# A change to a kernel

A Trainium2 kernel in raw Bass. Each change is traced through the code before it is run; then its result is given, and at the end why.

## The inputs

The reference program's inputs, by name, type and shape:

~~~text
x: float32 [3125, 64]
src: int32 [103125]
dst: int32 [103125]
edge_attr_64: float32 [103125, 64]
edge_attr_9: float32 [103125, 9]
L0_gnn_Wq: float32 [64, 64]
L0_gnn_bq: float32 [64]
L0_gnn_Wk: float32 [64, 64]
L0_gnn_bk: float32 [64]
L0_gnn_Wv: float32 [64, 64]
L0_gnn_bv: float32 [64]
L0_gnn_Wo: float32 [64, 64]
L0_gnn_bo: float32 [64]
L0_gnn_Wf: float32 [64, 64]
L0_gnn_bf: float32 [64]
L0_gnn_gamma: float32 [64]
L0_gnn_beta: float32 [64]
L1_gnn_Wq: float32 [64, 128]
L1_gnn_Cqk: float32 [64, 9, 128]
L1_gnn_Cv: float32 [64, 9, 128]
L1_gnn_k_w1: float32 [64, 64]
L1_gnn_k_b1: float32 [64]
L1_gnn_k_w2: float32 [64, 128]
L1_gnn_k_b2: float32 [128]
L1_gnn_v_w1: float32 [64, 64]
L1_gnn_v_b1: float32 [64]
L1_gnn_v_w2: float32 [64, 128]
L1_gnn_v_b2: float32 [128]
L1_gnn_W_out: float32 [128, 64]
L1_gnn_W_self: float32 [64, 64]
L1_gnn_gamma: float32 [64]
L1_gnn_beta: float32 [64]
~~~

## The kernel

This version passes the check below. Parts that the changes do not touch are left out, as marked.

~~~python
from contextlib import ExitStack
import concourse.bass as bass
from concourse import mybir
from concourse.alu_op_type import AluOpType as ALU
F32 = mybir.dt.float32
F32R = mybir.dt.float32r
BF16 = mybir.dt.bfloat16
I32 = mybir.dt.int32
I16 = mybir.dt.int16
ACT = mybir.ActivationFunctionType
AX = mybir.AxisListType
P = 128
N = 3125
D = 64
E = 103125
S = 9
H0, DH = 4, 16
H1 = 8
O1 = H1 * DH
NP, NJ = 125, 25
Q = 4
ST = Q * P
NST = -(-E // ST)
CH = 16
TC = 51
NT = CH * TC
EP = NT * P
U = TC * P
PAD = N
NTE = -(-E // P)
NTR = NST * Q
BIG = 1.5e38
LN_EPS = BN_EPS = 1e-5
# ... lines 34 to 36 left out
ML = P + 4
def need(eng, sem, n):
    if not isinstance(n, int) or n > 0:
        eng.wait_ge(sem, n)
def pipelined(eng, stages, depth=2):
    most, least = max(a for _, a in stages), min(a for _, a in stages)
    def step(it, i, b):
        for f, a in stages:
            if not isinstance(i, int) or 0 <= i + a < NST:
                f(it + (b + a) // depth, i + a, (b + a) % depth)
    first = max(1, -(-(depth - least) // depth))
    end = (NST - 1 - max(most, 0)) // depth
    for i in range(-max(most, 0), depth * first):
        step(i // depth, i, i % depth)
    with eng.Fori(first, end) as it:
        for b in range(depth):
            step(it, it * depth + b, b)
    for i in range(depth * end, NST - least):
        step(i // depth, i, i % depth)
def unrolled(stages, depth=2):
    most, least = max(a for _, a in stages), min(a for _, a in stages)
    for i in range(-most, NST - least):
        for f, a in stages:
            if 0 <= i + a < NST:
                f((i + a) // depth, i + a, (i + a) % depth)
def uses(b, depth):
    return (NST - b + depth - 1) // depth
class Chain:
    def __init__(self, eng, sem):
        self.eng, self.sem, self.n = eng, sem, 0
    def __call__(self, ins):
        ins.then_inc(self.sem, 1)
        self.n += 1
        self.eng.wait_ge(self.sem, self.n)
def bcast(ap, axis, n):
    ap = ap.unsqueeze(axis)
    shape = list(ap.shape)
    shape[axis] = n
    return ap.broadcast_to(shape)
def gnn(nc, x, src, dst, ea64, ea9, Wq0, bq0, Wk0, bk0, Wv0, bv0, Wo0, bo0, Wf0, bf0, g0, be0,
        Wq1, Cqk, Cv, kw1, kb1, kw2, kb2, vw1, vb1, vw2, vb2, Wout, Wself, g1, be1, out):
    ctx = ExitStack()
    def sb(name, shape, dt=F32, where=None):
        return (where or ctx).enter_context(nc.sbuf_tensor(name, shape, dt))
    def sem(name):
        return ctx.enter_context(nc.semaphore(name))
    def dram(name, shape, dt=F32):
        return nc.dram_tensor(name, shape, dt, kind="Internal").ap()
    with ctx:
# ... lines 86 to 106 left out
        bank = [ctx.enter_context(nc.psum_tensor(f"bank{k}", [P, 512], F32)) for k in range(8)]
        ident = sb("ident", [P, P])
# ... lines 109 to 137 left out
        W_SEM = sem("weights_loaded")
        def layer_norm(dve, step, src_ap, cen, sq, st, var_ready, std_ready, k):
            step(dve.tensor_reduce(st[:, 0, :], src_ap, AX.X, ALU.add))
            step(dve.tensor_scalar(st[:, 0, :], st[:, 0, :], 1.0 / D, None, ALU.mult))
            step(dve.tensor_tensor(cen, src_ap, bcast(st[:, 0, :], 2, D), ALU.subtract))
            step(dve.tensor_tensor(sq, cen, cen, ALU.mult))
            step(dve.tensor_reduce(st[:, 1, :], sq, AX.X, ALU.add))
            dve.tensor_scalar(st[:, 1, :], st[:, 1, :], 1.0 / D, LN_EPS, ALU.mult, ALU.add)\
               .then_inc(var_ready, 1)
            dve.wait_ge(std_ready, k)
            step(dve.reciprocal(st[:, 3, :], st[:, 2, :]))
            step(dve.tensor_tensor(cen, cen, bcast(st[:, 3, :], 2, D), ALU.mult))
        def roots(act, st, var_ready, std_ready, k):
            act.wait_ge(var_ready, k)
            nc.scalar.activation(st[:, 2, :], st[:, 1, :], ACT.Sqrt).then_inc(std_ready, 1)
        ph = ExitStack()
        with ph:
            def tsb(name, shape, dt=F32):
                return sb(name, shape, dt, ph)
            ones = tsb("ones", [P, P])
            row_l = tsb("row_l", [P, P])
            C = tsb("C", [P, 5, 2 * O1])
# ... lines 160 to 197 left out
            FILL_BEFORE = 17
# ... lines 199 to 226 left out
            with nc.Block() as block:
# ... lines 228 to 243 left out
                def _(act):
                    act.wait_ge(w2z, 3)
                    for a, b in loads0:
                        act.dma_start(a, b).then_inc(w0_in, 16)
                @block.gpsimd
                def _(pool):
# ... lines 250 to 254 left out
                    pool.memset(W1_odd[:, :], 0.0).then_inc(w2z, 1)
                    pool.memset(ident[:, :], 0.0).then_inc(poolc, 1)
                    pool.memset(row_l[:, :], 0.0).then_inc(poolc, 1)
                    pool.memset(ones[:, :], 1.0).then_inc(poolc, 1)
# ... lines 259 to 271 left out
                def _(dve):
                    step = Chain(dve, down_steps)
                    dve.wait_ge(near_in, 32)
                    step(dve.tensor_tensor(down[:, :], near[:, 0, :], near[:, 1, :], ALU.is_gt))
                    dve.tensor_reduce(downs[:, :], down[:, :], AX.X, ALU.add).then_inc(down_ready, 1)
                    dve.wait_ge(down_mm, 1)
                    step(dve.tensor_copy(unsorted[:, :], bank[0][:, 0:1]))
                @block.tensor
                def _(pe):
                    pe.wait_ge(poolc, 3)
                    pe.wait_ge(down_ready, 1)
                    nc.tensor.matmul(bank[0][:, 0:1], ones[:, :], downs[:, :], start=True, stop=True)\
                             .then_inc(down_mm, 1)
            sort_ph = ExitStack()
            with sort_ph:
                W = 1875
                all_dst = sb("all_dst", [NP, W], I32, sort_ph)
                below = sb("below", [NP, W], F32, sort_ph)
                part = sb("part", [NP, NJ], F32, sort_ph)
# ... lines 291 to 300 left out
                before = sb("before", [P, P], F32, sort_ph)
# ... lines 302 to 308 left out
                def sort_sem(name):
                    sort_sems.append(nc.alloc_semaphore(name=name))
                    return sort_sems[-1]
# ... lines 312 to 318 left out
                with nc.Block() as block:
                    @block.sync
                    def _(sp):
                        with sp.If(sp.value_load(unsorted[0:1, 0:1]) > 0):
# ... lines 323 to 330 left out
                            def load(t, n):
                                sp.wait_ge(tile_free, t + 1)
                                of_tile = dst_tab[bass.ds(t, 1), :]
                                sp.dma_start(dcol_i[:, :], of_tile.rearrange("a p -> p a"),
                                             allow_slow_non_contiguous=True).then_inc(tile_in, 16)
                                sp.dma_start(drow_i[:, :], of_tile.broadcast_to([P, P])).then_inc(tile_in, 16)
                                sp.dma_start(scol_i[:, :], src_tab[bass.ds(t, 1), :].rearrange("a p -> p a"),
                                             allow_slow_non_contiguous=True)\
                                  .then_inc(tile_in, 16)
                                sp.dma_start(rows64[0:n, :], ea64[bass.ds(t * P, n), :]).then_inc(tile_in, 16)
                                sp.dma_start(rows9[0:n, :], ea9[bass.ds(t * P, n), :]).then_inc(tile_in, 16)
# ... lines 342 to 378 left out
                    def _(dve):
                        with dve.If(dve.value_load(unsorted[0:1, 0:1]) > 0):
# ... lines 381 to 383 left out
                            with dve.Fori(0, E // W) as c:
                                dve.wait_ge(chunk_in, 16 * c + 16)
                                for j in range(NJ):
                                    dve.tensor_scalar(below[:, :], all_dst[:, :], node_n[:, j:j + 1], 0.0, ALU.is_le,
                                                      ALU.add, accum_out=part[:, j:j + 1]).then_inc(count_step, 1)
                                    dve.wait_ge(count_step, c * (NJ + 1) + j + 2)
                                dve.tensor_tensor(begin[:, :], begin[:, :], part[:, :], ALU.add).then_inc(count_step, 1)
                                dve.wait_ge(count_step, c * (NJ + 1) + NJ + 2)
                                dve.sem_inc(chunk_read, 1)
# ... lines 393 to 397 left out
                                def done(n):
                                    dve.wait_ge(place_step, t * ops + n)
# ... lines 400 to 417 left out
            with nc.Block() as block:
# ... lines 419 to 458 left out
                def _(act):
                    for n in range(2):
                        for half in range(2):
# ... lines 462 to 464 left out
                            nc.scalar.activation(dest[:, 512 * half:512 * half + w],
                                                 bank[2 * n + half][:, 0:w], ACT.Copy).then_inc(tpose_out, 1)
                    for half in range(2):
                        act.wait_ge(last_mm, half + 1)
                        w = 512 if half == 0 else NT - 512
                        nc.scalar.activation(lastrow[:, 512 * half:512 * half + w], bank[half][:, 0:w],
                                             ACT.Copy).then_inc(tpose_out, 1)
                    roots(act, st, var1, std1, 1)
                    for g, (a, b) in enumerate(hT_groups):
                        act.wait_ge(hT_mm, g + 1)
                        nc.scalar.activation(hT[0:D, a * NP:b * NP], bank[4 + g % 2][0:D, 0:(b - a) * NP],
                                             ACT.Copy).then_inc(hT_out, 1)
                    for g, (a, b) in enumerate(pj_groups):
                        act.wait_ge(proj_mm, g + 1)
                        nc.scalar.activation(kvq[:, a:b, :].rearrange("p a d -> p (a d)"),
                                             bank[6 + g % 2][0:NP, 0:(b - a) * 3 * D], ACT.Copy).then_inc(proj_out, 1)
                    act.wait_ge(W_SEM, n_weights)
                @block.gpsimd
# ... lines 483 to 595 left out
        TAIL = E - (NST - 1) * ST
        def load_rows(sp, i, t, a, got, got_tail):
            if not isinstance(i, int) or i < NST - 1:
                sp.dma_start(t, a[bass.ds(i * ST, ST), :].rearrange("(q p) d -> p q d", p=P)).then_inc(got, 16)
                return
            lo, q, n = i * ST, TAIL // P, TAIL % P
            sp.dma_start(t[:, 0:q, :], a[lo:lo + q * P, :].rearrange("(q p) d -> p q d", p=P)).then_inc(got, 16)
            sp.dma_start(t[0:n, q, :], a[lo + q * P:E, :]).then_inc(got_tail, 16)
        def load_either(sp, turn, flag, i, t, given, ordered, got, got_tail):
            sp.sem_inc(turn, 1)
            with sp.If(flag > 0):
                load_rows(sp, i, t, ordered, got, got_tail)
            with sp.Else():
                load_rows(sp, i, t, given, got, got_tail)
        def dst_rows(i):
            return dst16_tab[bass.ds(i * Q, Q), :].rearrange("q p -> (q p)").unsqueeze(0).broadcast_to([P, ST])
        ph = ExitStack()
        with ph:
            RING = 4
# ... lines 615 to 628 left out
            def edge_sem(name):
                edge_sems.append(nc.alloc_semaphore(name=name))
                return edge_sems[-1]
# ... lines 632 to 645 left out
            with nc.Block() as block:
                @block.gpsimd
                def _(pool):
                    def gather(it, i, b):
                        need(pool, feat_ready, i - RING + 1)
                        for q in range(Q):
                            pool.indirect_dma_start(
                                kv[b][:, q, :], None, kv0_tab,
                                bass.IndirectOffsetOnAxis(ap=src_i[:, i * Q + q:i * Q + q + 1], axis=0))\
                                .then_inc(kv_got[b], 16)
                    pool.memset(zq[:, :], 0.0).then_inc(zq_set, 1)
                    unrolled([(gather, 0)], RING)
# ... lines 658 to 661 left out
                    def load_q(it, i, b):
                        need(sp, qe_mm, i - RING + 1)
                        sp.dma_start(qs[b][:, :, :], q0_edge[bass.ds(i * ST, ST), :].rearrange(
                            "(q p) d -> p q d", p=P)).then_inc(qs_in[b], 16)
                    def load_ef(it, i, b):
                        need(sp, ef_mm, i - RING + 1)
                        load_either(sp, sp_turn, flag, i, ef[b][:, :, :], ea64, ea64_s, ef_in[b], ef_tail)
                    def fill_q1(it, i, b):
                        sp.dma_start(q1_edge[bass.ds(i * ST, ST), :].rearrange("(p n) d -> p (n d)", p=P), zq[:, :])\
                          .then_inc(q1_filled, 16)
                    def store_w(it, i, b):
                        sp.wait_ge(w_out, i * 2 + 2)
                        sp.dma_start(w_tab[bass.ds(i, 1)].rearrange("a p o -> p (a o)"),
                                     wsb[b][:, :, :].rearrange("p q o -> p (q o)")).then_inc(w_put[b], 16)
# ... lines 676 to 680 left out
                def _(act):
                    def take_dst(it, i, b):
                        need(act, spread_mm, i - 1)
                        nc.scalar.activation(dcol[b % 2][:, :], dst_e[:, bass.ds(i * Q, Q)], ACT.Copy).then_inc(dcol_set, 1)
                    def turned(it, i, b):
                        act.wait_ge(ef_mm, i + 1)
                        need(act, hid_mm, i - 1)
                        nc.scalar.activation(efT[b % 2][:, :], bank[4][:, 0:2 * P], ACT.Copy).then_inc(efT_out, 1)
                    def hidden(it, i, b):
                        act.wait_ge(hid_mm, i + 1)
                        need(act, w_mm, i * 2 - 2)
                        nc.scalar.activation(hid[b % 2][:, :, :].rearrange("o (h r) e -> o h r e", r=2),
                                             bank[5][:, :].rearrange("o (r h e) -> o h r e", r=2, h=2),
                                             ACT.Relu, bias=b1[:, 0:1]).then_inc(hid_out, 1)
                    def score(it, i, b):
                        act.wait_ge(score_ready, i + 1)
                        need(act, sum_mm, i - 1)
                        nc.scalar.activation(feat[b % 2][:, :, D:F0], sc[:, :, :], ACT.Exp).then_inc(exp_done, 1)
                    def sums(it, i, b):
                        act.wait_ge(sum_mm, i + 1)
                        need(act, rows_out[b], it * 16)
                        nc.scalar.activation(rows[b][:, :, :].rearrange("p q f -> p (q f)"),
                                             bank[2 + b % 2][:, 0:Q * F0], ACT.Copy).then_inc(rows_cp, 1)
                    def store(it, i, b):
                        act.wait_ge(rows_cp, i + 1)
                        act.dma_start(sum0_edge[bass.ds(i * ST, ST), :].rearrange("(q p) d -> p q d", p=P),
                                      rows[b][:, :, :]).then_inc(rows_out[b], 16)
# ... lines 708 to 711 left out
                def _(dve):
                    def build(it, i, b):
                        dve.wait_ge(spread_mm, i + 1)
                        need(dve, sum_mm, i - RING + 1)
                        dve.tensor_tensor(same[b][:, :, :], bank[7][:, :].rearrange("p (q e) -> p q e", q=Q),
                                          bcast(dst_e[:, bass.ds(i * Q, Q)], 2, P), ALU.is_equal)\
                           .then_inc(same_ready, 1)
# ... lines 719 to 735 left out
                    def weigh(it, i, b):
                        dve.wait_ge(exp_done, i + 1)
                        dve.tensor_tensor(
                            feat[b % 2][:, :, 0:D].rearrange("p q (h d) -> p q h d", d=DH),
                            kv[b][:, :, D:2 * D].rearrange("p q (h d) -> p q h d", d=DH),
                            bcast(feat[b % 2][:, :, D:F0], 3, DH), ALU.mult).then_inc(feat_ready, 1)
                    def bias(half):
                        def stage(it, i, b):
                            dve.wait_ge(w_mm, i * 2 + half + 1)
                            need(dve, w_put[b], it * 16)
                            dve.tensor_tensor(wsb[b][:, 2 * half:2 * half + 2, :],
                                              bank[6][:, :].rearrange("p (q o) -> p q o", q=2),
                                              bcast(b2[:, :], 1, 2), ALU.add).then_inc(w_out, 1)
                        return stage
                    pipelined(dve, [(body, 0), (build, 2), (weigh, 0), (bias(0), 0), (bias(1), 0)], RING)
                @block.tensor
                def _(pe):
                    def spread_q(it, i, b):
                        pe.wait_ge(same_ready, i + 1)
                        pe.wait_ge(qs_in[b], 16 * (it + 1))
                        need(pe, prod_ready, i - 1)
                        for q in range(Q):
                            ins = nc.tensor.matmul(bank[b % 2][:, q * D:(q + 1) * D], same[b][:, q, :], qs[b][:, q, :],
                                                   start=True, stop=True)
                        ins.then_inc(qe_mm, 1)
                    def sums(it, i, b):
                        pe.wait_ge(feat_ready, i + 1)
                        need(pe, rows_cp, i - 1)
                        for q in range(Q):
                            ins = nc.tensor.matmul(bank[2 + b % 2][:, q * F0:(q + 1) * F0], same[b][:, q, :],
                                                   feat[b % 2][:, q, :], start=True, stop=True)
                        ins.then_inc(sum_mm, 1)
                    def spread_dst(it, i, b):
                        pe.wait_ge(dcol_set, i + 1)
                        need(pe, same_ready, i)
                        for q in range(Q):
                            ins = nc.tensor.transpose(bank[7][:, q * P:(q + 1) * P],
                                                      dcol[b % 2][:, q:q + 1].broadcast_to([P, P]), ident[:, :])
                        ins.then_inc(spread_mm, 1)
                    def turn_ef(it, i, b):
                        pe.wait_ge(ef_in[b], 16 * (it + 1))
                        if isinstance(i, int) and i == NST - 1:
                            pe.wait_ge(ef_tail, 16)
                        need(pe, efT_out, i)
                        for r in range(2):
                            ins = nc.tensor.transpose(bank[4][:, r * P:(r + 1) * P],
                                                      ef[b][:, 2 * r:2 * r + 2, :].rearrange("p q d -> p (q d)"),
                                                      ident[:, :])
                        ins.then_inc(ef_mm, 1)
                    def m_hid(it, i, b):
                        pe.wait_ge(efT_out, i + 1)
                        need(pe, hid_out, i)
                        for r, w in enumerate((W1_even, W1_odd)):
                            ins = nc.tensor.matmul(bank[5][:, r * 2 * P:(r + 1) * 2 * P], w[:, :], efT[b % 2][:, :],
                                                   start=True, stop=True)
                        ins.then_inc(hid_mm, 1)
                    def m_w(half):
                        def stage(it, i, b):
                            pe.wait_ge(hid_out, i + 1)
                            need(pe, w_out, i * 2 + half)
                            for r in range(2):
                                ins = nc.tensor.matmul(bank[6][:, r * 2 * O1:(r + 1) * 2 * O1],
                                                       hid[b % 2][:, 2 * half + r, :], W2[:, :], start=True, stop=True)
                            ins.then_inc(w_mm, 1)
                        return stage
# ... lines 801 to 805 left out
        def load_last_rows(sp, lrows, sum_edge, got):
            of_tile = sum_edge.rearrange("(t p) f -> t p f", p=P)
            for g, (a, b) in enumerate(c_groups):
                sp.dma_start(lrows[0:b - a, g, :], of_tile[a:b, P - 1, :]).then_inc(got, 16)
        def feature_parts(F):
            bounds = (0, O1, O1 + H1, F2) if F == F2 else (0, F)
            return list(zip(bounds, bounds[1:]))
        def transpose_last_rows(pe, lrows, F, got, done):
            pe.wait_ge(got, 16 * len(c_groups))
            for k, (f0, f1) in enumerate(feature_parts(F)):
                for g, (a, b) in enumerate(c_groups):
                    ins = nc.tensor.transpose(bank[6 - 2 * k + g // 4][0:f1 - f0, (g % 4) * P:(g % 4) * P + b - a],
                                              lrows[0:b - a, g, f0:f1], ident[0:b - a, 0:b - a])
                    if g in (3, 6):
                        ins.then_inc(done, 1)
        def copy_last(act, last, F, mm, done):
            for k, (f0, f1) in enumerate(feature_parts(F)):
                for half in range(2):
                    act.wait_ge(mm, 2 * k + half + 1)
                    w = 512 if half == 0 else NTR - 512
                    nc.scalar.activation(last[0:f1 - f0, k, 512 * half:512 * half + w],
                                         bank[6 - 2 * k + half][0:f1 - f0, 0:w], ACT.Copy).then_inc(done, 1)
        def carry_over(dve, step, last, full, cshift, F, last_out):
            for k, (f0, f1) in enumerate(feature_parts(F)):
                dve.wait_ge(last_out, 2 * k + 2)
                f = slice(0, f1 - f0)
                step(dve.tensor_tensor_scan(full[f, k, :], cont[f, :], last[f, k, :], 0.0, ALU.mult, ALU.add))
                step(dve.memset(cshift[f, k, 0:1], 0.0))
                step(dve.tensor_copy(cshift[f, k, 1:], full[f, k, 0:NTR - 1]))
        ph = ExitStack()
        with ph:
# ... lines 837 to 860 left out
            with nc.Block() as block:
# ... lines 862 to 943 left out
                def _(act):
# ... lines 945 to 949 left out
                    for g, (a, b) in enumerate(groups4):
                        act.wait_ge(t_mm, g + 1)
                        nc.scalar.activation(wvT[0:D, a * NP:b * NP], bank[2 + g % 2][0:D, 0:(b - a) * NP],
                                             ACT.Copy).then_inc(t_out, 1)
                    for g, (a, b) in enumerate(groups4):
                        act.wait_ge(o_mm, g + 1)
                        nc.scalar.activation(hp[:, a:b, :].rearrange("p a d -> p (a d)"),
                                             bank[4 + g % 2][0:NP, 0:(b - a) * D], ACT.Copy).then_inc(o_out, 1)
                    roots(act, st, var3, std3, 1)
                    roots(act, st, var3, std3, 2)
                    for g, (a, b) in enumerate(groups4):
                        act.wait_ge(u_mm, g + 1)
                        nc.scalar.activation(hT[0:D, a * NP:b * NP], bank[6 + g % 2][0:D, 0:(b - a) * NP],
                                             ACT.Copy).then_inc(u_out, 1)
                    for g, (a, b) in enumerate(groups4):
                        act.wait_ge(q_mm, g + 1)
                        nc.scalar.activation(q1n[:, a:b, :].rearrange("p a d -> p (a d)"),
                                             bank[g % 2][0:NP, 0:(b - a) * O1], ACT.Copy).then_inc(q_out, 1)
                @block.vector
                def _(dve):
# ... lines 970 to 974 left out
                    step(dve.tensor_tensor(own[:, :, :], own[:, :, :], bcast(has[:, :], 2, F0), ALU.mult))
                    step(dve.tensor_tensor(car[:, :, :], car[:, :, :], bcast(over[:, :], 2, F0), ALU.mult))
                    step(dve.tensor_tensor(own[:, :, :], own[:, :, :], car[:, :, :], ALU.add))
                    step(dve.tensor_scalar(zr[:, :, :], own[:, :, D:F0], 1.0, None, ALU.add))
                    step(dve.reciprocal(zr[:, :, :], zr[:, :, :]))
                    for h in range(H0):
                        step(dve.tensor_tensor(wv[:, :, h * DH:(h + 1) * DH], own[:, :, h * DH:(h + 1) * DH],
                                               zr[:, :, h:h + 1].broadcast_to([NP, NJ, DH]), ALU.mult))
                    dve.sem_inc(wv_ready, 1)
                    dve.wait_ge(o_out, len(groups4))
                    layer_norm(dve, step, hp[:, :, :], cen[:, :, :], sq[:, :, :], st, var3, std3, 1)
                    step(dve.tensor_tensor(cen[:, :, :], cen[:, :, :], bcast(g0b[:, :], 1, NJ), ALU.mult))
                    step(dve.tensor_tensor(cen[:, :, :], cen[:, :, :], bcast(be0b[:, :], 1, NJ), ALU.add))
                    step(dve.tensor_tensor(hp[:, :, :], hp[:, :, :], cen[:, :, :], ALU.add))
                    step(dve.tensor_tensor(xs[:, :, :], xs[:, :, :], hp[:, :, :], ALU.add))
                    layer_norm(dve, step, xs[:, :, :], cen[:, :, :], sq[:, :, :], st, var3, std3, 2)
                    dve.tensor_scalar(cen[:, :, :], cen[:, :, :], 0.0, None, ALU.max).then_inc(h1_ready, 1)
        ph = ExitStack()
        with ph:
            RING = 4
            sh = [sb(f"sh{b}", [P, Q, S], F32, ph) for b in range(RING)]
            xg = [sb(f"xg{b}", [P, Q, D], F32, ph) for b in range(RING)]
            qs = [sb(f"qs1{b}", [P, Q, O1], F32, ph) for b in range(2)]
            drow = [sb(f"drow1{b}", [P, ST], I16, ph) for b in range(2)]
            same = [sb(f"same1{b}", [P, Q, P], F32, ph) for b in range(RING)]
            mask = [sb(f"mask{b}", [Q * H1, ML], BF16, ph) for b in range(RING)]
            attn = [sb(f"attn{b}", [P, Q * H1], F32, ph) for b in range(2)]
            upto_max = sb("upto_max", [Q * H1, P], F32, ph)
            seg_max = sb("seg_max", [P, P], F32, ph)
            below = [sb(f"below{b}", [P, Q * H1], F32, ph) for b in range(2)]
            va = [sb(f"va{b}", [P, Q, O1 + H1], F32, ph) for b in range(2)]
            rows = [sb(f"rowt{b}", [P, Q, F2], F32, ph) for b in range(RING)]
            z = [sb(f"z{b}", [P, Q, S * D], F32, ph) for b in range(2)]
            z_hi = [sb(f"z_hi{b}", [P, 5, Q * P], F32R, ph) for b in range(2)]
            z_lo = [sb(f"z_lo{b}", [P, 4, Q * P], F32R, ph) for b in range(2)]
            wsb = [sb(f"win{b}", [P, Q, 2 * O1], F32, ph) for b in range(2)]
            kvs = [sb(f"kvs{b}", [P, Q, 2 * O1], F32, ph) for b in range(RING)]
            kq = sb("kq", [P, Q * O1], F32, ph)
            q_of = [sb(f"q_of{b}", [P, Q * O1], F32, ph) for b in range(2)]
            q_taken = sem("q_taken")
            sh_in = [sem(f"sh_in{b}") for b in range(RING)]
            w_in = [sem(f"w_in{b}") for b in range(RING)]
            qs_in = [sem(f"qs1_in{b}") for b in range(RING)]
            drow_in = [sem(f"drow1_in{b}") for b in range(RING)]
            x_got = [sem(f"x_got{b}") for b in range(RING)]
            mask_in = [sem(f"mask_in{b}") for b in range(RING)]
            rows_out = [sem(f"rowt_out{b}") for b in range(RING)]
            max_zero, attn_mm, upto_ready, seg_ready, seg_mm = sem("max_zero"), sem("attn_mm"), sem("upto_ready"), sem("seg_ready"), sem("seg_mm")
            below_ready, exp_done, max_copied = sem("below_ready"), sem("exp1_done"), sem("max_copied")
            va_ready, sum_mm, rows_cp = sem("va_ready"), sem("sum1_mm"), sem("rowt_cp")
            sh_tail, sh_turn = sem("sh_tail"), sem("sh_turn")
            z_ready, zT_mm, hi_out, lo_out = sem("z_ready"), sem("zT_mm"), sem("hi_out"), sem("lo_out")
            same_ready, qe_mm, a_mm, kv_ready = sem("same1_ready"), sem("qe1_mm"), sem("a_mm"), sem("kv_ready")
            kq_ready, attn_ready = sem("kq_ready"), sem("attn_ready")
            COLS = [slice(c * P, (c + 1) * P) for c in range(4)] + [slice((S - 2) * D, S * D)]
            ZB = [0, 1, 2, 0, 1]
            ZB_FREE = [-1, 0, -2, 1, 2]
            SHARED, SUMS = 3, 4
            with nc.Block() as block:
                @block.sync
                def _(sp):
                    flag = sp.value_load(unsorted[0:1, 0:1])
                    def load_sh(it, i, b):
                        need(sp, z_ready, (i - RING + 1) * 2)
                        load_either(sp, sh_turn, flag, i, sh[b][:, :, :], ea9, ea9_s, sh_in[b], sh_tail)
                    def load_drow(it, i, b):
                        need(sp, same_ready, i - 1)
                        sp.dma_start(drow[b % 2][:, :], dst_rows(i)).then_inc(drow_in[b], 16)
                    def load_q(it, i, b):
                        need(sp, qe_mm, i - 1)
                        sp.dma_start(qs[b % 2][:, :, :], q1_edge[bass.ds(i * ST, ST), :].rearrange(
                            "(q p) d -> p q d", p=P)).then_inc(qs_in[b], 16)
                    def load_w(it, i, b):
                        need(sp, kv_ready, i * 2 - 2)
                        sp.dma_start(wsb[b % 2][:, :, :].rearrange("p q o -> p (q o)"),
                                     w_tab[bass.ds(i, 1)].rearrange("a p o -> p (a o)")).then_inc(w_in[b], 16)
                    def load_mask(it, i, b):
                        need(sp, seg_ready, i - RING + 1)
                        sp.dma_start(mask[b][:, :], mask_tab[bass.ds(i * Q, Q), :].unsqueeze(1).broadcast_to([Q, H1, ML]))\
                          .then_inc(mask_in[b], 16)
                    def store(it, i, b):
                        sp.wait_ge(rows_cp, i * 2 + 2)
                        sp.dma_start(sum1_edge[bass.ds(i * ST, ST), :].rearrange("(q p) d -> p q d", p=P),
                                     rows[b][:, :, :]).then_inc(rows_out[b], 16)
# ... lines 1059 to 1062 left out
                def _(pool):
                    def gather_x(it, i, b):
                        need(pool, z_ready, (i - RING + 1) * 2)
                        for q in range(Q):
                            pool.indirect_dma_start(
                                xg[b][:, q, :], None, h1_tab,
                                bass.IndirectOffsetOnAxis(ap=src_i[:, i * Q + q:i * Q + q + 1], axis=0))\
                                .then_inc(x_got[b], 16)
                    def times_q(it, i, b):
                        pool.wait_ge(kv_ready, i * 2 + 2)
                        pool.wait_ge(q_taken, i + 1)
                        need(pool, attn_ready, i)
                        pool.tensor_tensor(kq[:, :].rearrange("p (q o) -> p q o", q=Q), kvs[b][:, :, 0:O1],
                                           q_of[b % 2][:, :].rearrange("p (q o) -> p q o", q=Q), ALU.mult)\
                            .then_inc(kq_ready, 1)
                    unrolled([(times_q, -1), (gather_x, 4)], RING)
                @block.tensor
                def _(pe):
                    def t_z(k):
                        def stage(it, i, b):
                            if k == 0:
                                pe.wait_ge(z_ready, i * 2 + 2)
                            need(pe, lo_out, i * 5 + ZB_FREE[k])
                            for q in range(Q):
                                ins = nc.tensor.transpose(bank[ZB[k]][:, q * P:(q + 1) * P],
                                                          z[b % 2][:, q, COLS[k]], ident[:, :])
                            ins.then_inc(zT_mm, 1)
                        return stage
                    def spread_q(it, i, b):
                        pe.wait_ge(same_ready, i + 1)
                        pe.wait_ge(qs_in[b], 16 * (it + 1))
                        need(pe, below_ready, i - 1)
                        need(pe, max_copied, i - 1)
                        for q in range(Q):
                            ins = nc.tensor.matmul(bank[SHARED][:, q * O1:(q + 1) * O1], same[b][:, q, :], qs[b % 2][:, q, :],
                                                   start=True, stop=True)
                        ins.then_inc(qe_mm, 1)
                    def m_acc(q):
                        def stage(it, i, b):
                            pe.wait_ge(lo_out, i * 5 + 5)
                            need(pe, kv_ready, i * 2 + q // 2 - 1)
                            e = slice(q * P, (q + 1) * P)
                            parts = [(z_hi, C_hi, c) for c in range(5)] + [(z_hi, C_lo, c) for c in range(5)]\
                                + [(z_lo, C_hi, c) for c in range(4)]
                            for n, (zt, ct, c) in enumerate(parts):
                                ins = nc.tensor.matmul(bank[6 + q // 2][:, (q % 2) * 2 * O1:(q % 2 + 1) * 2 * O1],
                                                       zt[b % 2][:, c, e], ct[:, c, :],
                                                       start=(n == 0), stop=(n == len(parts) - 1))
                            if q % 2:
                                ins.then_inc(a_mm, 1)
                        return stage
                    def turn_logits(it, i, b):
                        pe.wait_ge(attn_ready, i + 1)
                        if isinstance(i, int) and i == NST - 1:
                            pe.wait_ge(max_copied, i)
                            pe.wait_ge(below_ready, i)
                        else:
                            pe.wait_ge(q_taken, i + 2)
                        nc.tensor.transpose(bank[SHARED][0:Q * H1, 0:P], attn[b % 2][:, :], ident[:, :]).then_inc(attn_mm, 1)
                    def turn_max(it, i, b):
                        pe.wait_ge(seg_ready, i + 1)
                        nc.tensor.transpose(bank[SHARED][:, 0:P], seg_max[:, :], ident[:, :])\
                                 .then_inc(seg_mm, 1)
                    def sums(it, i, b):
                        pe.wait_ge(va_ready, i + 1)
                        need(pe, rows_cp, i * 2)
                        for q in range(Q):
                            f = slice((q % 2) * (O1 + H1), (q % 2 + 1) * (O1 + H1))
                            ins = nc.tensor.matmul(bank[SUMS + q // 2][:, f], same[b][:, q, :], va[b % 2][:, q, :],
                                                   start=True, stop=True)
                        ins.then_inc(sum_mm, 1)
                    pipelined(pe, [(t_z(0), 1), (t_z(1), 1), (turn_max, -2), (sums, -3), (m_acc(0), 0), (t_z(2), 1),
                                   (t_z(3), 1), (m_acc(1), 0), (t_z(4), 1), (spread_q, 0), (m_acc(2), 0),
                                   (turn_logits, -1), (m_acc(3), 0)], RING)
                @block.scalar
                def _(act):
                    def hi(k):
                        def stage(it, i, b):
                            act.wait_ge(zT_mm, i * 5 + k + 1)
                            need(act, a_mm, i * 2 - 2)
                            f = slice(D, 2 * D) if k == 4 else slice(0, P)
                            nc.scalar.activation(z_hi[b % 2][f, k, :], bank[ZB[k]][f, :], ACT.Copy).then_inc(hi_out, 1)
                        return stage
                    def take_q(it, i, b):
                        act.wait_ge(qe_mm, i + 1)
                        need(act, kq_ready, i - 1)
                        nc.scalar.activation(q_of[b % 2][:, :], bank[SHARED][:, :], ACT.Copy).then_inc(q_taken, 1)
                    def copy_max(it, i, b):
                        act.wait_ge(seg_mm, i + 1)
                        act.wait_ge(below_ready, i + 1)
                        need(act, rows_out[b], it * 16)
                        nc.scalar.activation(rows[b][:, :, O1 + H1:F2], bank[SHARED][:, 0:Q * H1].rearrange(
                            "p (q h) -> p q h", h=H1), ACT.Copy).then_inc(max_copied, 1)
                    def weights(it, i, b):
                        act.wait_ge(below_ready, i + 1)
                        need(act, sum_mm, i - 1)
                        nc.scalar.activation(va[b % 2][:, :, O1:O1 + H1], below[b % 2][:, :].rearrange(
                            "p (q h) -> p q h", h=H1), ACT.Exp).then_inc(exp_done, 1)
                    def take_sums(it, i, b):
                        act.wait_ge(sum_mm, i + 1)
                        need(act, rows_out[b], it * 16)
                        for half in range(2):
                            nc.scalar.activation(rows[b][:, 2 * half:2 * half + 2, 0:O1 + H1],
                                                 bank[SUMS + half][:, 0:2 * (O1 + H1)].rearrange(
                                                     "p (q f) -> p q f", q=2), ACT.Copy).then_inc(rows_cp, 1)
                    pipelined(act, [(hi(0), 1), (hi(1), 1), (copy_max, -2), (weights, -2), (take_sums, -3), (hi(2), 1),
                                    (hi(3), 1), (hi(4), 1), (take_q, 0)], RING)
                @block.vector
                def _(dve):
                    dve.memset(seg_max[:, :], 0.0).then_inc(max_zero, 1)
                    dve.wait_ge(max_zero, 1)
                    def outer(half):
                        tiles = slice(half * Q // 2, (half + 1) * Q // 2)
                        def stage(it, i, b):
                            if half == 0:
                                dve.wait_ge(x_got[b], 16 * Q * (it + 1))
                                dve.wait_ge(sh_in[b], 16 * (it + 1))
                                if isinstance(i, int) and i == NST - 1:
                                    dve.wait_ge(sh_tail, 16)
                                need(dve, zT_mm, i * 5 - 5)
                            dve.tensor_tensor(z[b % 2][:, tiles, :].rearrange("p q (s d) -> p q s d", d=D),
                                              bcast(xg[b][:, tiles, :], 2, S), bcast(sh[b][:, tiles, :], 3, D),
                                              ALU.mult).then_inc(z_ready, 1)
                        return stage
                    def lo(k):
                        def stage(it, i, b):
                            dve.wait_ge(hi_out, i * 5 + k + 1)
                            need(dve, a_mm, i * 2 - 2)
                            if k == 4:
                                dve.tensor_tensor(z_hi[b % 2][0:D, 4, :], bank[ZB[4]][D:2 * D, :],
                                                  z_hi[b % 2][D:2 * D, 4, :].bitcast(F32), ALU.subtract).then_inc(lo_out, 1)
                                return
                            dve.tensor_tensor(z_lo[b % 2][:, k, :], bank[ZB[k]][:, :], z_hi[b % 2][:, k, :].bitcast(F32),
                                              ALU.subtract).then_inc(lo_out, 1)
                        return stage
                    def product(half):
                        def stage(it, i, b):
                            if half == 0:
                                need(dve, kq_ready, i - RING + 1)
                                dve.wait_ge(w_in[b], 16 * (it + 1))
                            dve.wait_ge(a_mm, i * 2 + half + 1)
                            dve.tensor_tensor(kvs[b][:, 2 * half:2 * half + 2, :], wsb[b % 2][:, 2 * half:2 * half + 2, :],
                                              bank[6 + half][:, :].rearrange("p (q o) -> p q o", q=2), ALU.mult)\
                               .then_inc(kv_ready, 1)
                        return stage
                    def logits(it, i, b):
                        dve.wait_ge(kq_ready, i + 1)
                        need(dve, attn_mm, i - 1)
                        dve.tensor_reduce(attn[b % 2][:, :], kq[:, :].rearrange("p (g d) -> p g d", d=DH), AX.X, ALU.add)\
                           .then_inc(attn_ready, 1)
                    def segment_max(it, i, b):
                        dve.wait_ge(attn_mm, i + 1)
                        dve.wait_ge(mask_in[b], 16 * (it + 1))
                        dve.tensor_tensor_scan(upto_max[:, :], mask[b][:, 0:P], bank[SHARED][0:Q * H1, 0:P], -BIG,
                                               ALU.add, ALU.max).then_inc(upto_ready, 1)
                        dve.wait_ge(upto_ready, i + 1)
                        need(dve, seg_mm, i)
                        rev = slice(None, None, -1)
                        dve.tensor_tensor_scan(seg_max[0:Q * H1, rev], mask[b][:, 1:P + 1][:, rev], upto_max[:, rev], -BIG,
                                               ALU.add, ALU.max).then_inc(seg_ready, 1)
                    def subtract(it, i, b):
                        dve.wait_ge(seg_mm, i + 1)
                        need(dve, exp_done, i - 1)
                        dve.tensor_tensor(below[b % 2][:, :], attn[b % 2][:, :], bank[SHARED][:, 0:Q * H1], ALU.subtract)\
                           .then_inc(below_ready, 1)
                    def weigh(it, i, b):
                        dve.wait_ge(exp_done, i + 1)
                        dve.tensor_tensor(va[b % 2][:, :, 0:O1].rearrange("p q (h d) -> p q h d", d=DH),
                                          kvs[b][:, :, O1:2 * O1].rearrange("p q (h d) -> p q h d", d=DH),
                                          bcast(va[b % 2][:, :, O1:O1 + H1], 3, DH), ALU.mult).then_inc(va_ready, 1)
                    def build(it, i, b):
                        dve.wait_ge(drow_in[b], 16 * (it + 1))
                        need(dve, sum_mm, i - RING + 1)
                        dve.tensor_tensor(same[b][:, :, :], drow[b % 2][:, :].rearrange("p (q e) -> p q e", q=Q),
                                          bcast(dst_e[:, bass.ds(i * Q, Q)], 2, P), ALU.is_equal)\
                           .then_inc(same_ready, 1)
# ... lines 1239 to 1241 left out
        ph = ExitStack()
        with ph:
# ... lines 1244 to 1275 left out
            with nc.Block() as block:
                @block.gpsimd
                def _(pool):
                    pool.memset(onesn[:, :], 1.0).then_inc(ones7, 1)
                    for j in range(NJ):
                        pool.indirect_dma_start(
                            own[:, j, :], None, sum1_edge,
                            bass.IndirectOffsetOnAxis(ap=last_i[:, j:j + 1], axis=0)).then_inc(own_got, 16)
                    pool.wait_ge(c_put, 16 * 7)
                    for j in range(NJ):
                        pool.indirect_dma_start(
                            car[:, j, :], None, carry1_tab,
                            bass.IndirectOffsetOnAxis(ap=tile_i[:, j:j + 1], axis=0)).then_inc(car_got, 16)
                @block.sync
                def _(sp):
                    load_last_rows(sp, lrows, sum1_edge, last_got)
                    for g, (a, b) in enumerate(c_groups):
                        sp.wait_ge(c_out, g + 1)
                        sp.dma_start(carry1_tab[a:b, :], crows[0:b - a, g, :]).then_inc(c_put, 16)
                    sp.wait_ge(c_put, 16 * 7)
                    sp.wait_ge(x_ready, 1)
                    sp.dma_start(out.rearrange("(p j) d -> p j d", j=NJ), xs[:, :, :]).then_inc(out_sem, 16)
                    sp.wait_ge(out_sem, 16)
# ... lines 1299 to 1336 left out
                def _(act):
# ... lines 1338 to 1341 left out
                    for n, (a, b) in enumerate(halves):
                        nc.scalar.activation(keep[:, a:b], bank[2 + n][:, 0:b - a], ACT.Copy).then_inc(keep_out, 1)
                    for g, (a, b) in enumerate(c_groups):
                        act.wait_ge(c_mm, g + 1)
# ... lines 1346 to 1349 left out
                    for g, (a, b) in enumerate(groups4):
                        act.wait_ge(t_mm, g + 1)
                        nc.scalar.activation(updT[:, a * NP:b * NP], bank[2 + g % 2][:, 0:(b - a) * NP],
                                             ACT.Copy).then_inc(t_out, 1)
                    for g, (a, b) in enumerate(groups8):
                        act.wait_ge(o_mm, g + 1)
                        nc.scalar.activation(o[:, a:b, :].rearrange("p a d -> p (a d)"),
                                             bank[4 + g % 2][0:NP, 0:(b - a) * D], ACT.Copy).then_inc(o_out, 1)
                    act.wait_ge(var7, 1)
                    nc.scalar.activation(stat[:, 3, :], stat[:, 2, :], ACT.Sqrt).then_inc(std7, 1)
                @block.vector
                def _(dve):
                    step = Chain(dve, d7)
                    V, EX, MX = 0, 1, 2
# ... lines 1364 to 1429 left out
_INS = ["x", "src", "dst", "edge_attr_64", "edge_attr_9", "L0_gnn_Wq", "L0_gnn_bq", "L0_gnn_Wk", "L0_gnn_bk",
# ... lines 1431 to 1434 left out
def kernel(**inputs):
# ... lines 1436 to 1440 left out
    for name in _INS:
        a = np.ascontiguousarray(inputs[name])
        arrays[f"in_{name}"] = a
        args.append(nc.dram_tensor(f"in_{name}", a.shape, mybir.dt.from_np(a.dtype), kind="ExternalInput").ap())
    out = nc.dram_tensor("out", (N, D), F32, kind="ExternalOutput").ap()
# ... lines 1446 to 1448 left out
~~~

## The check

Each version is built for the chip and then run in the instruction-level simulator with its race detector on. The run must end, and the outputs must be finite and agree with the reference within bounds. A version can fail by a data race, a semaphore race, a deadlock, NaN or inf, wrong values, a read of memory that it has not written, or a refusal by the build. The simulator fills memory that was never written with NaN and refuses most reads of bytes that still belong to an earlier tile. The race detector takes semaphore waits and drains, with what follows from them, as order. Queue order serves between TensorE's matmuls and transposes, except in the row-tile case below; on another engine it does not order a compute instruction's write after an earlier compute instruction's read, whatever the distance. It also counts as data races, when nothing orders them, two engines on one PSUM bank and 32-partition quadrant, reads included; two matmuls from different row tiles of one tiling mode into one bank and quadrant; and two Pool instructions in which different Q7 cores both read or both write the same 16 partitions, the cores being counted from each operand's start partition. A wait on an engine's compute instruction covers its earlier compute instructions. Most reads of SBUF or PSUM bytes last written under another tensor's name are refused, padding included.

## Change 1, to the kernel above

~~~diff
--- before.py
+++ after.py
@@ -1026,7 +1026,9 @@
             z_ready, zT_mm, hi_out, lo_out = sem("z_ready"), sem("zT_mm"), sem("hi_out"), sem("lo_out")
             same_ready, qe_mm, a_mm, kv_ready = sem("same1_ready"), sem("qe1_mm"), sem("a_mm"), sem("kv_ready")
             kq_ready, attn_ready = sem("kq_ready"), sem("attn_ready")
-            COLS = [slice(c * P, (c + 1) * P) for c in range(4)] + [slice((S - 2) * D, S * D)]
+            LAST = slice((S - 1) * D, S * D)
+            def of_half(rows_ap, r):
+                return rows_ap.rearrange("p (h r e) -> p h r e", r=2, e=P)[:, :, r, :]
             ZB = [0, 1, 2, 0, 1]
             ZB_FREE = [-1, 0, -2, 1, 2]
             SHARED, SUMS = 3, 4
@@ -1083,9 +1085,10 @@
                             if k == 0:
                                 pe.wait_ge(z_ready, i * 2 + 2)
                             need(pe, lo_out, i * 5 + ZB_FREE[k])
-                            for q in range(Q):
-                                ins = nc.tensor.transpose(bank[ZB[k]][:, q * P:(q + 1) * P],
-                                                          z[b % 2][:, q, COLS[k]], ident[:, :])
+                            turned = [z[b % 2][:, q, k * P:(k + 1) * P] for q in range(Q)] if k < 4 else \
+                                [z[b % 2][:, 2 * h:2 * h + 2, LAST] for h in range(Q // 2)]
+                            for q, part in enumerate(turned):
+                                ins = nc.tensor.transpose(bank[ZB[k]][:, q * P:(q + 1) * P], part, ident[:, :])
                             ins.then_inc(zT_mm, 1)
                         return stage
                     def spread_q(it, i, b):
@@ -1140,8 +1143,14 @@
                         def stage(it, i, b):
                             act.wait_ge(zT_mm, i * 5 + k + 1)
                             need(act, a_mm, i * 2 - 2)
-                            f = slice(D, 2 * D) if k == 4 else slice(0, P)
-                            nc.scalar.activation(z_hi[b % 2][f, k, :], bank[ZB[k]][f, :], ACT.Copy).then_inc(hi_out, 1)
+                            if k < 4:
+                                nc.scalar.activation(z_hi[b % 2][:, k, :], bank[ZB[k]][:, :], ACT.Copy).then_inc(hi_out, 1)
+                                return
+                            for r in range(2):
+                                f = slice(r * D, (r + 1) * D)
+                                ins = nc.scalar.activation(of_half(z_hi[b % 2][f, 4, :], r),
+                                                           bank[ZB[4]][f, 0:2 * P].rearrange("p (h e) -> p h e", e=P), ACT.Copy)
+                            ins.then_inc(hi_out, 1)
                         return stage
                     def take_q(it, i, b):
                         act.wait_ge(qe_mm, i + 1)
@@ -1189,8 +1198,12 @@
                             dve.wait_ge(hi_out, i * 5 + k + 1)
                             need(dve, a_mm, i * 2 - 2)
                             if k == 4:
-                                dve.tensor_tensor(z_hi[b % 2][0:D, 4, :], bank[ZB[4]][D:2 * D, :],
-                                                  z_hi[b % 2][D:2 * D, 4, :].bitcast(F32), ALU.subtract).then_inc(lo_out, 1)
+                                for r in range(2):
+                                    f, g = slice(r * D, (r + 1) * D), slice((1 - r) * D, (2 - r) * D)
+                                    ins = dve.tensor_tensor(of_half(z_hi[b % 2][g, 4, :], r),
+                                                            bank[ZB[4]][f, 0:2 * P].rearrange("p (h e) -> p h e", e=P),
+                                                            of_half(z_hi[b % 2][f, 4, :], r).bitcast(F32), ALU.subtract)
+                                ins.then_inc(lo_out, 1)
                                 return
                             dve.tensor_tensor(z_lo[b % 2][:, k, :], bank[ZB[k]][:, :], z_hi[b % 2][:, k, :].bitcast(F32),
                                               ALU.subtract).then_inc(lo_out, 1)
~~~

### Trace

1. The hunks in diff order.
 - Constants: `COLS` goes. `LAST = slice(512, 576)` and `of_half`, a strided view over a 512-column row, arrive.
 - `t_z(k)`: for k < 4 the operand is `z[b % 2][:, q, k * P:(k + 1) * P]`. For k = 4 there are two transposes of `z[b % 2][:, 2 * h:2 * h + 2, LAST]` into bank 1, columns 0 to 255. The `zT_mm` increment line is not touched.
 - `hi(4)`: two ScalarE copies from bank 1 into `z_hi[..., 4, :]`, with `hi_out` on the second.
 - `lo(4)`: two VectorE subtractions into `z_hi[..., 4, :]`, with `lo_out` on the second.

2. Names. `COLS` appears in the printed code only in its definition and the old `t_z`. `part`, `turned`, `f` and `g` are locals of their stage. The lists read `z`, `b`, `k` and `LAST` from closures. The conditional parses as one list or the other. Nothing is lost in the printed lines.

3. `t_z` for k < 4. The old `COLS[c]` was `slice(c * P, (c + 1) * P)`, so k = 3 reads columns 384 to 511. That is identical to before, with four transposes per stage.

4. `t_z(4)`, values. `z` is `[128, 4, 576]` with column s*64 + d. `LAST` selects s = 8. For h = 0 the operand covers q = 0 and 1, 64 columns each, so its free size is 128 in order (r, d). The transpose gives bank 1 row r*64 + d, column h*128 + e, equal to z[e, 2h + r, 8, d]. For h = 1 it fills columns 128 to 255 with q = 2 and 3. Each output is `[128, 128]`, 512 bytes per partition, inside one 2 KiB bank.

5. Is a stationary or moving operand with two free dims legal? The operand is `[128, 2, 64]` with steps 576 and 1. Its dim 0 is one partition row, and the later dims stay within the row: the last element is at 3*576 + 575 = 2303 of 2304. The Trainium skill's SBUF page describes an operand as a start address plus step and count pairs in a 4-D layout, with dim 0 alone naming partitions. This form fits, and the largest step, 576, is far below the 16-bit limit. The printed passing code hands TensorE only two-dimensional data operands (`ef` is merged first by a rearrange), so the builder's own shape test for three dims is not exercised there. The instruction form is legal; a builder assertion on rank stays a residual risk.

6. `z` ordering. `t_z(0)` waits `z_ready` at i*2 + 2, so both halves of `outer` are done for item i, and k = 4 follows on the same TensorE queue. For reuse, `outer` at i needs `zT_mm` >= i*5 - 5. At i = 2 that is 5, the five stages of item 0. The k = 4 increment sits on the second transpose, and TensorE matmuls complete in program order. This closes.

7. Bank 1 ordering. `ZB = [0, 1, 2, 0, 1]`, so k = 1 and k = 4 share bank 1. `t_z(4)` needs `lo_out` >= i*5 + 2. For i = 0 that is 2, meaning `lo(1)` of item 0 has finished; `lo(1)` itself waited on `hi_out` 2, so `hi(1)` has finished too. `t_z(1)` of item 1 needs `lo_out` >= 5 + 0, reached only by the second subtraction of `lo(4)` of item 0. A wait on it covers the first subtraction and, through `hi_out` 5, both copies. Columns 256 to 511 keep old k = 1 data, but every k = 4 reader takes `0:2 * P`.

8. `hi(4)` by hand. `z_hi[b % 2][f, 4, :]` is `[64, 512]`. The rearrange with r = 2 and e = 128 leaves h = 2, and `[:, :, r, :]` gives columns (2h + r)*128 + e. For r = 0, rows 0 to 63 are written at columns 0 to 127 and 256 to 383. For r = 1, rows 64 to 127 are written at 128 to 255 and 384 to 511. The source is viewed as `[64, 2, 128]` over 256 columns, so shapes match. By step 4 each value is the s = 8 entry of q = 2h + r. Partition starts are 0 and 64, and element starts are 4-byte aligned.

9. `hi(4)` ordering. `act.wait_ge(zT_mm, i * 5 + k + 1)` is 5 for i = 0, the last k = 4 transpose. `need(act, a_mm, i * 2 - 2)` at i = 2 asks for 2, so all four `m_acc` of item 0 have read slot 0; those in turn waited on `lo_out`, so the old VectorE writes are past. The two copies write disjoint partitions. One increment per stage keeps `hi_out` at five per item.

10. `lo(4)` by hand. For r = 0, f is rows 0 to 63 and g is 64 to 127. Bank rows 0 to 63 minus `z_hi` rows 0 to 63 at even q go to rows 64 to 127 at even q. For r = 1, rows 64 to 127 at odd q produce rows 0 to 63 at odd q. One input is PSUM and one SBUF, so the limit of one PSUM tensor input holds, and the two-SBUF-input quadrant hang of the Trainium skill's VectorE page does not apply. The bitcast is 4 bytes to 4 bytes and keeps the view's shape. The destination stays F32R, as in the old subtraction.

11. Do the two adjacent subtractions race? The first writes rows 64 to 127 at columns 0-127 and 256-383. The second reads rows 64 to 127 at columns 128-255 and 384-511. The second writes rows 0 to 63 at odd q, while the first read rows 0 to 63 at even q. The column sets interleave but share no byte, so there is neither a read after write nor a write after read between them. A test by bounding range would call this an overlap; by actual bytes there is none. Against ScalarE, both are ordered by `dve.wait_ge(hi_out, i * 5 + k + 1)`, which is met by the second copy.

12. Is `z_hi[..., 4, :]` complete for `m_acc`? Rows 0 to 63 hold hi at even q and lo at odd q; rows 64 to 127 hold lo at even q and hi at odd q. All 128 by 512 elements are written before `lo_out` reaches i*5 + 5, which `m_acc` waits for.

13. Do swapped halves change the sum? `m_acc` multiplies slice 4 by `C_hi` and `C_lo`. The old layout had lo in rows 0 to 63 and hi in 64 to 127, both against `C_hi[:, 4, :]`. A right answer there needs both halves of `C_hi` to hold the s = 8 weights, and then the halves may trade places. For `C_lo` the old layout proves only that rows 64 to 127 are right, because lo times `C_lo` is negligible. For even q, hi now meets rows 0 to 63 of `C_lo`. The lines filling `C`, `C_hi` and `C_lo` are left out. If the low part is the remainder over the whole slice, the result is the same.

14. First and last trips. Slots use `b % 2` with RING 4, matching item parity. Stage lists and semaphore increments are unchanged, so the prologue, loop and last item keep their counts and no wait loses its source.

15. Forecast. No printed line shows a fault. Residual risks are the builder's view of a three-dim transpose operand and the unseen rows 0 to 63 of `C_lo`. The riskiest new access is the second subtraction's read of `z_hi` beside the first one's write. It is closed by `[:, :, r, :]`, which keeps their columns apart, and by the `hi_out` wait. A pass is expected.

Verdict before the run: it passes the check (chance of passing: 77 in 100).

### Result

The version was refused by the build.

~~~text
AssertionError: matmul: the stationary operand (lhsT) lowers to [[2304, 128], [576, 2], [1, 64]], which must be a [K, M] pattern with exactly one free dimension (got 3 dims including the partition dim); slice or rearrange lhsT so its free dims merge (the compiler back end: "RHS AP can only have one free dimension")
  line 1137, in _: pipelined(pe, [(t_z(0), 1), (t_z(1), 1), (turn_max, -2), (sums, -3), (m_acc(0), 0), (t_z(2), 1),
  line 50, in pipelined: step(i // depth, i, i % depth)
  line 46, in step: f(it + (b + a) // depth, i + a, (b + a) % depth)
  line 1091, in stage: ins = nc.tensor.transpose(bank[ZB[k]][:, q * P:(q + 1) * P], part, ident[:, :])
~~~

## Trying a fix

The builder allows lhsT one free dim. At k = 4, `z[b % 2][:, 2 * h:2 * h + 2, LAST]` lowers to three pairs: 2304 (4 * 576) over 128 partitions, 576 between the two q, and 1 over 64 columns. A merge would need a q step of 64, not 576. Step 5 called this form legal and left the builder's rank test as a risk; the new k = 4 list in `turned` sets it off. The repair can place the last 64 columns of neighbouring q side by side. A separate `z_last` of `[P, Q, D]` does that and keeps two transposes; a rearrange of the old `z` cannot. `outer` must then write both tensors before its `z_ready` increment. The k < 4 slices and the printed `m_acc` operands have one free dim already.

~~~diff
--- before.py
+++ after.py
@@ -1005,5 +1005,6 @@
             va = [sb(f"va{b}", [P, Q, O1 + H1], F32, ph) for b in range(2)]
             rows = [sb(f"rowt{b}", [P, Q, F2], F32, ph) for b in range(RING)]
-            z = [sb(f"z{b}", [P, Q, S * D], F32, ph) for b in range(2)]
+            z = [sb(f"z{b}", [P, Q, (S - 1) * D], F32, ph) for b in range(2)]
+            z_last = [sb(f"z_last{b}", [P, Q, D], F32, ph) for b in range(2)]
             z_hi = [sb(f"z_hi{b}", [P, 5, Q * P], F32R, ph) for b in range(2)]
             z_lo = [sb(f"z_lo{b}", [P, 4, Q * P], F32R, ph) for b in range(2)]
@@ -1027,5 +1028,4 @@
             same_ready, qe_mm, a_mm, kv_ready = sem("same1_ready"), sem("qe1_mm"), sem("a_mm"), sem("kv_ready")
             kq_ready, attn_ready = sem("kq_ready"), sem("attn_ready")
-            LAST = slice((S - 1) * D, S * D)
             def of_half(rows_ap, r):
                 return rows_ap.rearrange("p (h r e) -> p h r e", r=2, e=P)[:, :, r, :]
@@ -1087,5 +1087,5 @@
                             need(pe, lo_out, i * 5 + ZB_FREE[k])
                             turned = [z[b % 2][:, q, k * P:(k + 1) * P] for q in range(Q)] if k < 4 else \
-                                [z[b % 2][:, 2 * h:2 * h + 2, LAST] for h in range(Q // 2)]
+                                [z_last[b % 2][:, 2 * h:2 * h + 2, :].rearrange("p q d -> p (q d)") for h in range(Q // 2)]
                             for q, part in enumerate(turned):
                                 ins = nc.tensor.transpose(bank[ZB[k]][:, q * P:(q + 1) * P], part, ident[:, :])
@@ -1191,5 +1191,8 @@
                                 need(dve, zT_mm, i * 5 - 5)
                             dve.tensor_tensor(z[b % 2][:, tiles, :].rearrange("p q (s d) -> p q s d", d=D),
-                                              bcast(xg[b][:, tiles, :], 2, S), bcast(sh[b][:, tiles, :], 3, D),
+                                              bcast(xg[b][:, tiles, :], 2, S - 1), bcast(sh[b][:, tiles, 0:S - 1], 3, D),
+                                              ALU.mult)
+                            dve.tensor_tensor(z_last[b % 2][:, tiles, :], xg[b][:, tiles, :],
+                                              sh[b][:, tiles, S - 1:S].broadcast_to([P, Q // 2, D]),
                                               ALU.mult).then_inc(z_ready, 1)
                         return stage
~~~

`z_last` rows are 64 wide, so each pair merges into 128 contiguous columns. The two tensors hold 512 + 64 columns per q, the old total. `z_ready` stays at two per item; its increment sits on the second product and covers the first, also for reuse of `xg` and `sh`. The `zT_mm` wait guards both tensors. What remains is what the build refusal hid: the strided views in `hi(4)` and `lo(4)`, and likely whole-slice contents of `C_lo`. Chance of passing: 84 in 100.

The patched version passed the check.

The run confirms that the packed operand builds, and that the strided copies and subtractions give outputs within bounds; the patched version was not run on a chip. It does not show what `C_lo` holds, which the forecast guessed from left-out lines. The patch cures the fault and keeps both k = 4 transposes. It adds one product per half: `outer` issues four instructions per item, not two. No other printed place needs mending.

## Why change 1 failed

The deciding rule comes from the builder's message: the stationary operand may have exactly one free dim after merging, and `nc.tensor.transpose` passes its data as that operand. The Trainium skill's SBUF page describes the general form of an operand; the builder's rule for this one is narrower. Before the change, `z[b % 2][:, q, COLS[k]]` fixed a single q, which left one free dim.

On a chip. The build refuses this version, so no program exists and nothing reaches a chip.

The trace in hindsight. Step 5 went wrong. It computed the pattern correctly, "`[128, 2, 64]` with steps 576 and 1", then concluded "The instruction form is legal". That took the general 4-D layout as sufficient for TensorE's stationary operand. The step itself noted that the printed kernel hands TensorE only two-dimensional data operands, and that `ef` is merged by a rearrange first. That merge in `turn_ef` works because its slice takes whole rows of 64 columns, which lie side by side. It was a hint of the rule, not a statement of it.

Step 15 named the second subtraction as the riskiest access and left the operand's rank as a residual risk; the rank decided the case. Its sentence "No printed line shows a fault" is false: the k = 4 list in `turned` is printed, and its pattern has two free dims that do not merge. The patched version keeps both subtractions and passes, which bears out step 11 under the race detector. Step 13's open point on `C_lo` is settled only as far as the outputs agree with the reference within bounds.

To carry over. When a change slices a stationary matmul operand or transpose data across two dims, write out its step and count pairs and check that the free dims merge into one: the outer step must equal inner step times inner count.
